# A change to a kernel

A Trainium2 kernel in raw Bass. Each change is traced through the code before it is run; then its result is given, and at the end why.

## The inputs

From the reference program:

~~~python
kernel_name = 'mk_decoder_preln_d2_seqx_r8_7fca3c'
~~~

The reference program's inputs, by name, type and shape:

~~~text
x: float32 [4, 256, 128]
ctx_1024: float32 [4, 256, 128]
mask_BxS2_ik0: int32 [4, 256]
L0_attn_wq: float32 [128, 128]
L0_attn_wk: float32 [128, 128]
L0_attn_wv: float32 [128, 128]
L0_xattn_Wq: float32 [128, 128]
L0_xattn_Wk: float32 [128, 128]
L0_xattn_Wv: float32 [128, 128]
L0_xattn_Wo: float32 [128, 128]
L0_xattn_W_bias: float32 [256, 256]
L0_ffn_w_gate: float32 [8, 128]
L0_ffn_w_in: float32 [8, 512, 128]
L0_ffn_w_out: float32 [8, 128, 512]
L1_attn_Wq: float32 [128, 128]
L1_attn_bq: float32 [128]
L1_attn_Wk: float32 [128, 128]
L1_attn_bk: float32 [128]
L1_attn_Wv: float32 [128, 128]
L1_attn_bv: float32 [128]
L1_attn_Wo: float32 [128, 128]
L1_attn_bo: float32 [128]
L1_xattn_WQ: float32 [128, 128]
L1_xattn_WK: float32 [128, 128]
L1_xattn_WV: float32 [128, 128]
L1_xattn_WO: float32 [128, 128]
L1_ffn_Wg: float32 [4, 128, 4]
L1_ffn_bg: float32 [4, 4]
L1_ffn_W1: float32 [4, 128, 512]
L1_ffn_b1: float32 [4, 512]
L1_ffn_W2: float32 [4, 512, 128]
L1_ffn_b2: float32 [4, 128]
~~~

## The kernel

This version passes the check below. Parts that the changes do not touch are left out, as marked.

~~~python
import concourse.bass as bass
from concourse import mybir
from contextlib import ExitStack
B, T, D = 4, 256, 128
H, DH = 16, 8
P = 128
NT = B * T // P
TPB = T // P
HALF = B * T // 2
HPG = 4
G = H // HPG
QUAD = P // HPG
MAXROW = 3 * DH
# ... lines 14 to 17 left out
class OwnOrder:
    def __init__(self, engine, semaphore):
        self.engine, self.semaphore, self.base, self.n = engine, semaphore, 0, 0
    def mark(self, instruction):
        instruction.then_inc(self.semaphore, 1)
        self.n += 1
    def wait(self):
        self.engine.wait_ge(self.semaphore, self.base + self.n)
    def step(self, instruction):
        self.mark(instruction)
        self.wait()
    def loop(self, i, per):
        self.outer, self.per = self.base + self.n, per
        self.base, self.n = i * per + self.outer, 0
    def end(self, count):
        assert self.n == self.per, self.n
        self.base, self.n = self.outer + count * self.per, 0
def decoder_kernel(nc, w, out, stop=99):
    f32, f32r, bf16 = mybir.dt.float32, mybir.dt.float32r, mybir.dt.bfloat16
    ALU, ACT, AX = mybir.AluOpType, mybir.ActivationFunctionType, mybir.AxisListType
    ds = bass.ds
    ctx = ExitStack()
    with ctx:
        def sb(name, shape, dt=f32):
            return ctx.enter_context(nc.sbuf_tensor(name, shape, dt))
        def sem(name):
            return ctx.enter_context(nc.semaphore(name))
        x = sb("x", [P, NT, D])
        ident = sb("ident", [P, P])
        identb = sb("identb", [P, P], bf16)
        trib = sb("trib", [P, 2, TPB, T], bf16)
        one_row = sb("one_row", [P, 1])
# ... lines 50 to 61 left out
        wx1 = sb("wx1", [P, 2, D])
# ... lines 63 to 67 left out
        selr = sb("selr", [P, 2, G, 2, P], f32r)
        mean_w = sb("mean_w", [P, P])
        halfs = sb("halfs", [P, NT])
        v1_tok = sb("v1_tok", [P, NT, D])
        k1hi = sb("k1hi", [P, B * T], f32r)
        k1lo = sb("k1lo", [P, B * T], f32r)
        maskf = sb("maskf", [P, NT])
# ... lines 75 to 86 left out
        v_tok = sb_early("v_tok", [P, NT, D])
# ... lines 88 to 94 left out
        stats = sb("stats", [P, NT, 6])
        mv = sb("mv", [P, NT, 2])
        rstd = sb("rstd", [P, NT])
        vare = sb("vare", [P, NT])
        xn = sb("xn", [P, NT, D])
        xnT = sb("xnT", [P, B * T])
        big = sb("big", [P, 8192])
        bigr = sb("bigr", [P, 8192], f32r)
        ps = ctx.enter_context(nc.psum_tensor("ps", [P, 8, 512], f32))
        w1f = wo0[:, 0:E1, :, :].rearrange("p e c d -> p e (c d)")
        w2f = wi0[:, 0:E1, :, :]
        sel = big[:, 4096:6144].rearrange("p (a g i m) -> p a g i m", a=2, g=G, i=2)
        qt1 = big[:, 0:2048].rearrange("p (a n) -> p a n", a=2)
# ... lines 108 to 118 stand in the diff
        den = big[:, 1024:2048]
        yT = big[:, 2048:3072]
        prod = big[:, 0:2048].rearrange("p (i e d) -> p i e d", i=2, e=E0)
        qkv = big[:, 0:1536].rearrange("p (i t c) -> p i t c", i=2, t=TPB)
        kc = big[:, 1536:2048].rearrange("p (i t c) -> p i t c", i=2, t=TPB)
        rv = big[:, 2048:3080].rearrange("p (i t c) -> p i t c", i=2, t=TPB)
        qT = big[:, 3080:4104].rearrange("p (i a c) -> p i a c", i=2, a=2)
        bd = big[:, 4104:4680].rearrange("p (a c) -> p a c", a=2)
        part = big[:, 4680:4968].rearrange("p (a c) -> p a c", a=2)
        comb = big[:, 4968:5256].rearrange("p (a c) -> p a c", a=2)
        att2 = big[:, 5256:5512].rearrange("p (a c) -> p a c", a=2)
# ... lines 130 to 137 left out
        oN = sb("oN", [P, TPB, D])
        odif = sb("odif", [P, TPB, D])
        vmean = sb("vmean", [P, B, D])
# ... lines 141 to 145 left out
        lsel = sb("lsel", [P, NT * E0])
        half_sum = sb("half_sum", [P, NT])
        dif = sb("dif", [P, NT * E0])
        cw = sb("cw", [P, NT * E0])
        cwr = sb("cwr", [P, NT * E0], f32r)
        cwhl = sb("cwhl", [P, 4, 2 * E1])
        sel_e = sb("sel_e", [2 * E1, E1, P])
        oNT = sb("oNT", [P, TPB, P])
        rs = sb("rs", [P, TPB, H])
        S = {}
        def s(name):
# ... lines 157 to 163 stand in the diff
                sp.dma_start(dst, src).then_inc(s("ld_" + name), 16)
            load("x", x[:, :, :], w["x"].rearrange("(n p) d -> p n d", p=P))
            load("ident", ident[:, :], w["ident"])
# ... lines 167 to 171 left out
            load("sel", one_row[:, :], w["one_row"])
            load("xa0", wx0[:, :, :], w["wx0"])
            load("xa0", wbiasT[:, :, :], w["wbiasT"])
# ... lines 175 to 181 left out
            load("at1", bo1[:, :], w["bo1"].partition_broadcast(P))
            load("at1", sincos[:, :, :], w["sincos"])
            load("at1", diag[:, :], w["diag"])
            load("at1", diag_h[:, :], w["diag_h"])
            load("xa1", wx1[:, :, :], w["wx1"])
            load("xa1", trib[:, :, :, :], w["tri"])
            load("xa1", identb[:, :], w["identb"])
            load("xa1", mask_i[:, :], w["mask"])
            load("ff1", wg1[:, :, :], w["wg1"])
            load("ff1", bg1[:, :, :], w["bg1"].partition_broadcast(P))
            load("ff1", b1[:, :, :], w["b1"])
# ... lines 193 to 201 stand in the diff
            if stop < 5:
                for n, c in (("ff0", 2), ("gate0", 2), ("at1", 7), ("xa1", 4), ("ff1", 6), ("w1", 2), ("xa0", 2), ("ctx", 2)):
                    sp.wait_ge(s("ld_" + n), 16 * c)
        @block.gpsimd
        def _(pool):
            own = OwnOrder(pool, s("pool_own"))
# ... lines 208 to 230 stand in the diff
                c = slice(hf * HALF, hf * HALF + HALF)
                pool.wait_ge(s("at0_rot"), 2 * (u + 1))
                pool.tensor_tensor(qt1[:, qk, c], qt1[:, qk, c], qt2[:, qk, c], ALU.add).then_inc(s("at0_sum"), 1)
                pool.wait_ge(s("at0_hi"), u + 1)
                pool.tensor_tensor(qlo[:, qk, c], qt1[:, qk, c], qhi[:, qk, c].bitcast(f32), ALU.subtract
                                   ).then_inc(s("at0_lo"), 1)
            pool.wait_ge(s("at0_vev"), 2)
            attention_values("at0", v_tok)
            pool.wait_ge(s("ctx_ek"), 1)
            pool.tensor_tensor(ekv[:, :, :, :], ek[:, :, :, :], ekv[:, :, :, :], ALU.mult).then_inc(s("ctx_ekv"), 1)
            if stop == 0:
                return
            layernorm("xa0")
            if stop == 1:
                return
            layernorm("ff0")
            pool.wait_ge(s("ld_w1"), 32)
            own.mark(pool.tensor_copy(w1hi[:, :, :], w1f))
            own.mark(pool.tensor_copy(w2hi[:, :, :, :], w2f))
            own.wait()
            own.mark(pool.tensor_tensor(w1lo[:, :, :], w1f, w1hi[:, :, :].bitcast(f32), ALU.subtract))
            pool.tensor_tensor(w2lo[:, :, :, :], w2f, w2hi[:, :, :, :].bitcast(f32), ALU.subtract).then_inc(s("w1split"), 1)
# ... lines 253 to 258 left out
            pool.wait_ge(s("at1_xn"), NT)
            pool.tensor_tensor(x[:, :, :], x[:, :, :], bo1[:, :].unsqueeze(1).broadcast_to([P, NT, D]), ALU.add
                               ).then_inc(s("at1_bo"), 1)
            for b in range(B):
# ... lines 263 to 266 left out
                for t in range(TPB):
                    for a in range(2):
                        last = pool.tensor_scalar(rv[:, i, t, a * D:a * D + D], qkv[:, i, t, 2 * D:3 * D],
                                                  sincos[:, t, a:a + 1], None, ALU.mult)
                last.then_inc(s("at1_rv"), 1)
                pool.wait_ge(s("at1_nrm"), b + 1)
                pool.tensor_scalar(kc[:, i, :, :], qkv[:, i, :, D:2 * D], -1.0, 1.0, ALU.mult, ALU.add
                                   ).then_inc(s("at1_kc"), 1)
            if stop == 3:
                return
            layernorm("xa1")
            attention_values("xa1", v1_tok)
            if stop == 4:
                return
            layernorm("ff1")
            cur = xnT
            def round_(r):
                for u in range(2 * E1):
                    U, hf = 2 * E1 * r + u, u // E1
                    c = slice(hf * HALF, hf * HALF + HALF)
                    pool.wait_ge(s("ff1_cmb"), 2 + U + 1)
                    pool.wait_ge(s("ff1_pad"), 2 + U)
                    pool.tensor_tensor(cur[:, c], cur[:, c], yw[:, u % 2, :], ALU.add).then_inc(s("ff1_pad"), 1)
            with pool.Fori(0, R1) as r:
                round_(r)
# ... lines 292 to 298 stand in the diff
            act.sem_inc(s("ff1_ctev"), 1)
# ... lines 300 to 306 stand in the diff
                b, jt = n // TPB, n % TPB
                act.wait_ge(s("ctx_pe"), n + 1)
                act.activation(ek[:, jt, b, :], ps[:, n, 0:D], ACT.Copy)
                act.activation(ekv[:, jt, b, :], ps[:, n, D:2 * D], ACT.Copy)
                act.activation(v1_tok[:, n, :], ps[:, n, 2 * D:3 * D], ACT.Copy).then_inc(s("ctx_ev"), 1)
            for hf in range(2):
                act.wait_ge(s("ctx_pe"), NT + hf + 1)
                act.activation(k1hi[:, hf * HALF:hf * HALF + HALF], ps[:, hf, :], ACT.Copy).then_inc(s("ctx_ev"), 1)
            evacuate_xnT("at0")
            for hf in range(2):
                act.wait_ge(s("at0_v"), hf + 1)
                act.activation(v_tok[:, 4 * hf:4 * hf + 4, :], ps[:, 4 + hf, :].rearrange("p (n d) -> p n d", d=D),
                               ACT.Copy).then_inc(s("at0_vev"), 1)
            for u in range(4):
                qk, hf = u % 2, u // 2
                c = slice(hf * HALF, hf * HALF + HALF)
                act.wait_ge(s("at0_sum"), u + 1)
                act.activation(qhi[:, qk, c], qt1[:, qk, c], ACT.Copy).then_inc(s("at0_hi"), 1)
            act.wait_ge(s("ctx_kd"), 1)
            act.activation(ek[:, :, :, :], ek[:, :, :, :], ACT.Exp).then_inc(s("ctx_ek"), 1)
# ... lines 327 to 361 stand in the diff
                act.activation(we0[:, 4 * k:4 * k + 4, :], ps[:, 4 + k, :].rearrange("p (e d) -> p e d", d=D),
                               ACT.Copy).then_inc(s("we_ev"), 1)
            if stop == 0:
                return
            evacuate_xnT("xa0")
# ... lines 367 to 385 left out
            act.wait_ge(s("at1_aT"), B)
# ... lines 387 to 391 left out
            for hf in range(2):
                act.wait_ge(s("xa1_q"), hf + 1)
                act.activation(qhi[:, 0, hf * HALF:hf * HALF + HALF], ps[:, hf, :], ACT.Copy).then_inc(s("xa1_hi"), 1)
# ... lines 395 to 398 left out
            def spread_weights(U, u):
                act.wait_ge(s("ff1_bcd"), U + 1)
                act.activation(cwb[:, u % 8, :], ps[:, 6, :], ACT.Copy).then_inc(s("ff1_cwb"), 1)
            def gelus(U, u):
                for c in range(FC):
# ... lines 404 to 406 left out
                    act.activation(gel[:, c, :], ps[:, c, :], ACT.Gelu_apprx_tanh,
                                   bias=b1[:, u % E1, c:c + 1]).then_inc(s("ff1_gel"), 1)
# ... lines 409 to 411 left out
            def gate_rows(Hf, hf):
                act.wait_ge(s("ff1_ct"), Hf + 1)
                act.activation(cwT[:, hf, :], ps[0:2 * E1, 7, :], ACT.Copy).then_inc(s("ff1_ctev"), 1)
# ... lines 415 to 432 left out
            with act.Fori(0, R1 - 1) as r:
# ... lines 434 to 436 left out
        def _(dve):
            own = OwnOrder(dve, s("dve_own"))
            v = nc.vector
            for L in ("at0", "xa1"):
# ... lines 441 to 447 stand in the diff
                own.wait()
                for n in range(NT):
# ... lines 450 to 457 stand in the diff
            dve.wait_ge(s("ld_x"), 16)
            dve.wait_ge(s("ld_sel"), 32)
            own.mark(v.tensor_copy(selr[:, :, :, :, :], sel))
            layernorm("at0")
            dve.wait_ge(s("ctx_ev"), NT)
            m01, m23, mk = (big[:, n * 256:n * 256 + 256].rearrange("p (k d) -> p k d", k=TPB) for n in (16, 17, 18))
            own.mark(v.tensor_tensor(m01, ek[:, :, 0, :], ek[:, :, 1, :], ALU.max))
            own.mark(v.tensor_tensor(m23, ek[:, :, 2, :], ek[:, :, 3, :], ALU.max))
            own.wait()
            own.step(v.tensor_tensor(mk, m01, m23, ALU.max))
# ... lines 468 to 471 left out
            dve.wait_ge(s("ctx_ev"), NT + 2)
            for hf in range(2):
                c = slice(hf * HALF, hf * HALF + HALF)
                v.tensor_tensor(k1lo[:, c], ps[:, hf, :], k1hi[:, c].bitcast(f32), ALU.subtract).then_inc(s("ctx_lo"), 1)
            dve.wait_ge(s("ctx_vm"), 1)
            v.tensor_copy(vmean[:, :, :], ps[:, 2, :].rearrange("p (b d) -> p b d", b=B)).then_inc(s("ctx_lo"), 1)
            dve.wait_ge(s("ld_rope"), 16)
            for u in range(4):
                qk, hf = u % 2, u // 2
                c = slice(hf * HALF, hf * HALF + HALF)
                for part_, dst in ((0, qt1), (1, qt2)):
                    dve.wait_ge(s("at0_qk"), 2 * u + part_ + 1)
                    v.tensor_tensor(dst[:, qk, c].rearrange("p (b t) -> p b t", b=2),
                                    ps[:, 2 * qk + part_, :].rearrange("p (b t) -> p b t", b=2),
                                    rope[:, part_:part_ + 1, :].broadcast_to([P, 2, T]), ALU.mult
                                    ).then_inc(s("at0_rot"), 1)
# ... lines 488 to 534 stand in the diff
                dve.sem_inc(s("final"), 2)
            if stop == 0:
                return finish()
            layernorm("xa0")
            for hf in range(2):
                c = slice(hf * HALF, hf * HALF + HALF)
                dve.wait_ge(s("xa0_eq"), hf + 1)
                dve.wait_ge(s("xa0_dn"), hf + 1)
                own.step(v.scalar_tensor_tensor(den[:, c], eq[:, c], 1.0, ps[:, 1, :], ALU.add, ALU.mult))
                own.step(v.reciprocal(den[:, c], den[:, c]))
                v.tensor_tensor(yT[:, c], ps[:, 2, :], den[:, c], ALU.mult).then_inc(s("xa0_y"), 1)
                dve.wait_ge(s("xa0_o"), hf + 1)
                xb = x[:, 4 * hf:4 * hf + 4, :]
                v.tensor_tensor(xb, xb, ps[:, 3, :].rearrange("p (n d) -> p n d", d=D), ALU.add).then_inc(s("xa0_res"), 1)
# ... lines 549 to 592 left out
            def project(b):
                i = b % 2
                for t in range(TPB):
                    n = TPB * b + t
                    dve.wait_ge(s("at1_qkv"), n + 1)
                    v.tensor_tensor(qkv[:, i, t, :], ps[:, n % 2, 0:3 * D], bqkv1[:, :, :].rearrange("p a d -> p (a d)"),
                                    ALU.add).then_inc(s("at1_qe"), 1)
# ... lines 600 to 602 left out
                v.tensor_tensor(heads, heads, mxq[:, i, 0:TPB, :].unsqueeze(3).broadcast_to([P, TPB, 2 * H, DH]),
                                ALU.subtract).then_inc(s("at1_sub"), 1)
            project(0)
            for b in range(B):
# ... lines 607 to 618 left out
                v.tensor_scalar(qT[:, i, 1, :], ps[:, 6, 0:T], -1.0, 1.0, ALU.mult, ALU.add).then_inc(s("at1_qTe"), 1)
# ... lines 620 to 628 left out
                for t in range(TPB):
# ... lines 630 to 641 left out
                    v.tensor_tensor(att[:, t, :], att2[:, 0, :], att2[:, 1, :], ALU.add).then_inc(s("at1_att"), 1)
            dve.wait_ge(s("at1_bo"), 1)
            for hf in range(2):
                dve.wait_ge(s("at1_wo"), hf + 1)
                xb = x[:, 4 * hf:4 * hf + 4, :]
                own.mark(v.tensor_tensor(xb, xb, ps[:, hf, :].rearrange("p (n d) -> p n d", d=D), ALU.add))
            if stop == 3:
                return finish()
            layernorm("xa1")
            dve.wait_ge(s("ld_xa1"), 64)
            own.mark(v.tensor_scalar(maskf[:, :], mask_i[:, :], 0, None, ALU.not_equal))
            own.wait()
            for hf in range(2):
                c = slice(hf * HALF, hf * HALF + HALF)
                dve.wait_ge(s("xa1_hi"), hf + 1)
# ... lines 657 to 663 stand in the diff
            dve.wait_ge(s("ld_ff1"), 6 * 16)
            own.step(v.tensor_copy(sel_er[:, :, :], sel_e[:, :, :]))
            cur = xnT
            def split_cur(hf):
                c = slice(hf * HALF, hf * HALF + HALF)
                own.step(v.tensor_copy(xhi[:, c], cur[:, c]))
                v.tensor_tensor(xlo[:, c], cur[:, c], xhi[:, c].bitcast(f32), ALU.subtract).then_inc(s("ff1_xs"), 1)
            def gate_a(Hf, r):
                dve.wait_ge(s("ff1_lg"), Hf + 1)
                gates_before(ps[:, 7, 0:4 * E1].rearrange("p (n e) -> p n e", e=E1),
                             bg1[:, ds(r, 1), :].broadcast_to([P, 4, E1]), tie1[:, :, :], 4, E1
                             ).then_inc(s("ff1_dif"), 1)
            def gate_b(Hf):
# ... lines 677 to 682 left out
                v.tensor_tensor(cwhl[:, :, E1:2 * E1], c3, r3.bitcast(f32), ALU.subtract).then_inc(s("ff1_cwd"), 1)
# ... lines 684 to 693 left out
            def combine(U, u):
# ... lines 695 to 697 left out
                v.scalar_tensor_tensor(yw[:, u % 2, :], ps[:, 4 + u % 2, :], b2[:, u % E1:u % E1 + 1], cwb[:, u, :],
                                       ALU.add, ALU.mult).then_inc(s("ff1_cmb"), 1)
# ... lines 700 to 725 left out
            with dve.Fori(0, R1 - 1) as r:
                own.loop(r, per)
                round_(r, False)
                own.end(R1 - 1)
            round_(R1 - 1, True)
            for hf in range(2):
                dve.wait_ge(s("fin_T"), hf + 1)
                xb = x[:, 4 * hf:4 * hf + 4, :]
                v.tensor_tensor(xb, xb, ps[:, hf, :].rearrange("p (n d) -> p n d", d=D), ALU.add).then_inc(s("final"), 1)
# ... lines 735 to 748 stand in the diff
                          ).then_inc(s("ctx_pe"), 1)
            for hf in range(2):
                pe.wait_ge(s("ctx_ev"), hf + 1)
                pe.matmul(ps[:, hf, :], wctx[:, 3, :], ctxT[:, hf * HALF:hf * HALF + HALF], start=True, stop=True
                          ).then_inc(s("ctx_pe"), 1)
            pe.wait_ge(s("const"), 5)
            pe.wait_ge(s("ctx_ev"), NT)
            for b in range(B):
                for k in range(TPB):
                    last = pe.matmul(ps[:, 2, b * D:b * D + D], mean_w[:, :], v1_tok[:, TPB * b + k, :],
# ... lines 759 to 764 left out
            for hf in range(2):
                pe.wait_ge(s("at0_xnT"), hf + 1)
                c = slice(hf * HALF, hf * HALF + HALF)
# ... lines 768 to 771 left out
                for n in range(4):
                    tile = 4 * hf + n
                    last = pe.matmul(ps[:, 4 + hf, n * D:n * D + D], xnT[:, tile * P:tile * P + P], w0[:, 4, :],
# ... lines 775 to 862 stand in the diff
            pe.wait_ge(s("ld_ff0"), 32)
            for e in range(E0):
                for c in range(F0 // P):
# ... lines 866 to 870 left out
            transpose_xn("xa0")
# ... lines 872 to 924 left out
            for b in range(B):
# ... lines 926 to 940 left out
                for a in range(2):
                    for t in range(TPB):
                        keys = (qkv[:, i, t, D:2 * D], kc[:, i, t, :])[a]
# ... lines 944 to 961 left out
            pe.wait_ge(s("at1_aTe"), B)
# ... lines 963 to 996 left out
            def up(U, u):
                u = u % (2 * E1)
                hf, e = u // E1, u % E1
                if e == 0:
                    pe.wait_ge(s("ff1_ctev"), 1 + U // E1 + 1 if isinstance(U, int) else 0) if False else None
# ... lines 1002 to 1056 left out
def shape_constants():
# ... lines 1058 to 1062 left out
    pair = (np.arange(D) % DH) // 2
# ... lines 1064 to 1066 left out
    for g in range(G):
        for j in range(HPG):
            for d in range(DH):
                src = (HPG * g + j) * DH + d
# ... lines 1071 to 1131 left out
~~~

## The check

Each version is built for the chip and then run in the instruction-level simulator with its race detector on. The run must end, and the outputs must be finite and agree with the reference within bounds. A version can fail by a data race, a semaphore race, a deadlock, NaN or inf, wrong values, a read of memory that it has not written, or a refusal by the build. The simulator fills memory that was never written with NaN and refuses most reads of bytes that still belong to an earlier tile.

## Change 1, to the kernel above

~~~diff
--- before.py
+++ after.py
@@ -108,11 +108,13 @@
         qt2 = big[:, 2048:4096].rearrange("p (a n) -> p a n", a=2)
         qhi = bigr[:, 0:2048].rearrange("p (a n) -> p a n", a=2)
         qlo = bigr[:, 2048:4096].rearrange("p (a n) -> p a n", a=2)
-        stack = bigr[:, 4096:8192].rearrange("p (i a g t) -> p i a g t", i=2, a=2, g=G)
-        vaug = sb("vaug", [P, 2, TPB, H, QUAD])
-        nmax = sb("nmax", [P, 2, TPB, G, P])
-        prob = big[:, 4096:6144].rearrange("p (s k t) -> p s k t", s=4, k=TPB)
-        oT = big[:, 6144:8192].rearrange("p (i g t) -> p i g t", i=2, g=G)
+        qs = sb("qs", [P, G, T], f32r)
+        ks = sb("ks", [P, G, T], f32r)
+        km = bigr[:, 4096:8192].rearrange("p (h t) -> p h t", h=H)
+        vaug = sb("vaug", [P, TPB, H, QUAD])
+        nmax = sb("nmax", [P, TPB, G, P])
+        prob = big[:, 0:4096].rearrange("p (s k t) -> p s k t", s=8, k=TPB)
+        oT = big[:, 6144:7168].rearrange("p (g t) -> p g t", g=G)
         gt, eqt = (xn[:, n:n + 4, :].rearrange("p n d -> p (n d)") for n in (0, 4))
         we0 = big[:, 7168:8192].rearrange("p (e d) -> p e d", e=E0)
         eq = big[:, 0:1024]
@@ -157,7 +159,27 @@
             if name not in S:
                 S[name] = sem(name)
             return S[name]
+        LAYERS = ("at0", "xa0", "ff0", "at1", "xa1", "ff1")
         block = ctx.enter_context(nc.Block())
+        def wait(engine, semaphore, value):
+            if not isinstance(value, int) or value > 0:
+                engine.wait_ge(semaphore, value)
+        def there(b):
+            return not isinstance(b, int) or b >= 0
+        def pipelined(engine, step):
+            def batch(b, first, follow):
+                for k in range(H):
+                    if not first:
+                        step(H + k, b - 1, follow)
+                    step(k, b, follow)
+            for k in range(H // 2, H):
+                step(k, -1, True)
+            batch(0, True, True)
+            with engine.Fori(1, B - 1) as b:
+                batch(b, False, True)
+            batch(B - 1, False, False)
+            for k in range(H, 2 * H):
+                step(k, B - 1, None)
         @block.sync
         def _(sp):
             def load(name, dst, src):
@@ -193,9 +215,27 @@
             load("ff1", b2[:, :], w["b2"])
             load("ff1", tie1[:, :, :], w["tie1"].partition_broadcast(P))
             load("ff1", sel_e[:, :, :], w["sel_e"])
+            def attention_keys(L):
+                def keys(b, g):
+                    if g % 2 == 0:
+                        sp.wait_ge(s(L + "_ksev"), 1 + 2 * b + g // 2 + 1)
+                        sp.sem_inc(s("keys_stacked"), 1)
+                    sp.wait_ge(s(L + "_s"), H * b + HPG * g + HPG)
+                    for j in range(HPG):
+                        rows = slice(QUAD * j, QUAD * j + QUAD)
+                        sp.dma_start(km[rows, HPG * g + j, :].bitcast(f32), ks[rows, g, :].bitcast(f32)
+                                     ).then_inc(s(L + "_km%d" % g), 16)
+                for g in range(G):
+                    keys(0, g)
+                with sp.Fori(1, B) as b:
+                    for g in range(G):
+                        keys(b, g)
+            attention_keys("at0")
             sp.wait_ge(s("we_pe"), E0)
             load("w1", w1f, w["w1"])
             load("w1", w2f, w["w2"])
+            if stop >= 4:
+                attention_keys("xa1")
             sp.wait_ge(s("final"), 2)
             sp.dma_start(out.rearrange("(n p) d -> p n d", p=P), x[:, :, :]).then_inc(s("stored"), 16)
             sp.wait_ge(s("stored"), 16)
@@ -208,23 +248,23 @@
             pool.sem_inc(s("ff1_pad"), 2)
             pool.memset(halfs[:, :], -0.5).then_inc(s("const"), 1)
             pool.memset(mean_w[:, :], 1.0 / T).then_inc(s("const"), 1)
-            pool.memset(nmax[:, :, :, :, :], 0.0).then_inc(s("const"), 1)
-            pool.memset(vaug[:, :, :, :, :], 0.0).then_inc(s("const"), 1)
-            pool.wait_ge(s("const"), 4)
-            pool.memset(vaug[:, :, :, :, DH:DH + 1], 1.0).then_inc(s("const"), 1)
+            pool.memset(nmax[:, :, :, :], 0.0).then_inc(s("const"), 1)
+            pool.memset(vaug[:, :, :, :], 0.0).then_inc(s("const"), 1)
+            pool.memset(km[:, :, :].bitcast(f32), 0.0).then_inc(s("const"), 1)
             pool.wait_ge(s("const"), 5)
+            pool.memset(vaug[:, :, :, DH:DH + 1], 1.0).then_inc(s("const"), 1)
+            pool.wait_ge(s("const"), 6)
             def layernorm(L):
-                pool.wait_ge(s(L + "_mv"), NT)
+                pool.wait_ge(s("ln_mv"), NT * (LAYERS.index(L) + 1))
                 own.step(pool.tensor_scalar(vare[:, :], mv[:, :, 1], LN_EPS, None, ALU.add))
-                pool.tensor_tensor(rstd[:, :], vare[:, :], halfs[:, :], ALU.pow).then_inc(s(L + "_rstd"), 1)
+                pool.tensor_tensor(rstd[:, :], vare[:, :], halfs[:, :], ALU.pow).then_inc(s("ln_rstd"), 1)
             def attention_values(L, vals):
-                with pool.Fori(0, B // 2) as pair:
-                    for i in range(2):
-                        b = 2 * pair + i
-                        pool.wait_ge(s(L + "_pv"), H * b + H)
-                        pool.tensor_copy(vaug[:, i, :, :, 0:DH],
-                                         vals[:, ds(TPB * b, TPB), :].rearrange("p k (h d) -> p k h d", d=DH)
-                                         ).then_inc(s(L + "_vaug"), 1)
+                with pool.Fori(0, B) as b:
+                    for g in range(G):
+                        pool.wait_ge(s(L + "_pv"), G * b + g + 1)
+                        pool.tensor_copy(vaug[:, :, HPG * g:HPG * g + HPG, 0:DH],
+                                         vals[:, ds(TPB * b, TPB), HPG * DH * g:HPG * DH * (g + 1)]
+                                         .rearrange("p k (h d) -> p k h d", d=DH)).then_inc(s(L + "_vaug"), 1)
             layernorm("at0")
             for u in range(4):
                 qk, hf = u % 2, u // 2
@@ -292,7 +332,8 @@
         @block.scalar
         def _(act):
             for L in ("at0", "xa1"):
-                act.sem_inc(s(L + "_stkev"), 2)
+                act.sem_inc(s(L + "_qsev"), 1)
+                act.sem_inc(s(L + "_ksev"), 1)
                 act.sem_inc(s(L + "_exp"), 2)
                 act.sem_inc(s(L + "_oT"), 1)
             act.sem_inc(s("ff1_gel"), 4)
@@ -300,7 +341,7 @@
             act.sem_inc(s("ff1_cwb"), 1)
             def evacuate_xnT(L):
                 for hf in range(2):
-                    act.wait_ge(s(L + "_xT"), hf + 1)
+                    act.wait_ge(s("ln_xT"), 2 * LAYERS.index(L) + hf + 1)
                     act.activation(xnT[:, hf * HALF:hf * HALF + HALF], ps[:, 6 + hf, :], ACT.Copy
                                    ).then_inc(s(L + "_xnT"), 1)
             for n in range(NT):
@@ -327,35 +368,41 @@
             act.wait_ge(s("ctx_bd"), 1)
             act.activation(expbT[:, :, :], expbT[:, :, :], ACT.Exp).then_inc(s("ctx_ek"), 1)
             def attention(L, causal):
-                with act.Fori(0, B // 2) as pair:
-                    for i in range(2):
-                        b = 2 * pair + i
-                        for n in range(4):
-                            side, gg = n % 2, n // 2
-                            act.wait_ge(s(L + "_stk"), 4 * b + n + 1)
-                            dst = stack[:, i, side, 2 * gg:2 * gg + 2, :]
-                            src = ps[:, 6 + side, :].rearrange("p (g t) -> p g t", g=2)
-                            if side:
-                                act.activation(dst, src, ACT.Identity, bias=one_row[:, :]).then_inc(s(L + "_stkev"), 1)
-                            else:
-                                act.activation(dst, src, ACT.Copy).then_inc(s(L + "_stkev"), 1)
-                        for h in range(H):
-                            hh = H * b + h
-                            act.wait_ge(s(L + "_s"), hh + 1)
-                            act.wait_ge(s(L + "_pv"), hh + 32 - 3)
-                            act.activation(prob[:, h % 4, :, :],
-                                           ps[:, 2 + h % 2, :].rearrange("p (k t) -> p k t", k=TPB),
+                def stacked_keys(b, gg):
+                    act.wait_ge(s(L + "_kstk"), 2 * b + gg + 1)
+                    for g in (2 * gg, 2 * gg + 1):
+                        wait(act, s(L + "_km%d" % g), 16 * HPG * b)
+                    act.activation(ks[:, 2 * gg:2 * gg + 2, :], ps[:, 7, :].rearrange("p (g t) -> p g t", g=2),
+                                   ACT.Identity, bias=one_row[:, :]).then_inc(s(L + "_ksev"), 1)
+                def stacked_queries(b, gg):
+                    act.wait_ge(s(L + "_qstk"), 2 * b + gg + 1)
+                    act.activation(qs[:, 2 * gg:2 * gg + 2, :], ps[:, 6, :].rearrange("p (g t) -> p g t", g=2),
+                                   ACT.Copy).then_inc(s(L + "_qsev"), 1)
+                def step(k, b, follow):
+                    if 6 <= k < H + 6:
+                        h = k - 6
+                        if there(b):
+                            act.wait_ge(s(L + "_s"), H + H * b + h + 1)
+                            if h % HPG == 0:
+                                act.wait_ge(s(L + "_pv"), G + G * b + h // HPG - 1)
+                            act.activation(prob[:, h % 8, :, :], ps[:, 2 + h % 2, :].rearrange("p (k t) -> p k t", k=TPB),
                                            ACT.Exp, scale=DH ** -0.5).then_inc(s(L + "_exp"), 1)
-                            if h in (9, 15):
-                                gg = 0 if h == 9 else 1
-                                act.wait_ge(s(L + "_pv"), H * b + 32 + 8 * gg + 8)
-                                act.activation(oT[:, i, 2 * gg:2 * gg + 2, :],
-                                               ps[:, 4, :].rearrange("p (g t) -> p g t", g=2), ACT.Copy
-                                               ).then_inc(s(L + "_oT"), 1)
-                        if causal:
-                            act.wait_ge(s(L + "_onT"), b + 1)
-                            act.activation(oNT[:, :, :], ps[:, 5, 0:TPB * P].rearrange("p (t n) -> p t n", t=TPB),
-                                           ACT.Copy).then_inc(s(L + "_onTev"), 1)
+                    if k == 6 and there(b):
+                        stacked_queries(b, 1)
+                    if k == H - 2 and follow:
+                        stacked_queries(b + 1, 0)
+                    if k in (H - 8, H - 2) and follow:
+                        stacked_keys(b + 1, int(k == H - 2))
+                    if k in (16, 24) and there(b):
+                        gg = k // 8 - 2
+                        act.wait_ge(s(L + "_pv"), G + G * b + 2 * gg + 2)
+                        act.activation(oT[:, 2 * gg:2 * gg + 2, :], ps[:, 4, :].rearrange("p (g t) -> p g t", g=2),
+                                       ACT.Copy).then_inc(s(L + "_oT"), 1)
+                    if causal and k == 28 and there(b):
+                        act.wait_ge(s(L + "_onT"), b + 1)
+                        act.activation(oNT[:, :, :], ps[:, 7, 0:TPB * P].rearrange("p (t n) -> p t n", t=TPB),
+                                       ACT.Copy).then_inc(s(L + "_onTev"), 1)
+                pipelined(act, step)
             attention("at0", False)
             for k in range(2):
                 act.wait_ge(s("we_pe"), 4 * (k + 1))
@@ -441,7 +488,7 @@
                 dve.sem_inc(s(L + "_red"), 2)
                 dve.sem_inc(s(L + "_mrg"), 1)
                 dve.sem_inc(s(L + "_on"), 1)
-                dve.sem_inc(s(L + "_res"), 1)
+                dve.sem_inc(s(L + "_res"), TPB)
             dve.sem_inc(s("ff1_glo"), 4)
             dve.sem_inc(s("ff1_cmb"), 2)
             def layernorm(L):
@@ -450,8 +497,8 @@
                     own.mark(v.bn_stats(stats[:, n, :], x[:, n, :]))
                 own.wait()
                 for n in range(NT):
-                    v.bn_aggr(mv[:, n, :], stats[:, n, :]).then_inc(s(L + "_mv"), 1)
-                dve.wait_ge(s(L + "_rstd"), 1)
+                    v.bn_aggr(mv[:, n, :], stats[:, n, :]).then_inc(s("ln_mv"), 1)
+                dve.wait_ge(s("ln_rstd"), LAYERS.index(L) + 1)
                 for n in range(NT):
                     v.tensor_scalar(xn[:, n, :], x[:, n, :], mv[:, n, 0:1], rstd[:, n:n + 1], ALU.subtract, ALU.mult
                                     ).then_inc(s(L + "_xn"), 1)
@@ -488,47 +535,50 @@
             dve.wait_ge(s("ld_xa0"), 32)
             v.tensor_tensor(expbT[:, :, :], wbiasT[:, :, :], wbiasT[:, :, :], ALU.subtract).then_inc(s("ctx_bd"), 1)
             def attention(L, causal):
-                with dve.Fori(0, B // 2) as pair:
-                    own.loop(pair, 2 * (TPB * 3 if causal else TPB * 2))
-                    for i in range(2):
-                        b = 2 * pair + i
-                        for k in range(H + 2):
-                            if k < H:
-                                dve.wait_ge(s(L + "_mx"), H * b + k + 1)
-                                g, j = k // HPG, k % HPG
-                                col = QUAD * j + MAXROW
-                                v.tensor_reduce(nmax[:, i, :, g, col:col + 1],
-                                                ps[:, k % 2, :].rearrange("p (t k) -> p t k", t=TPB), AX.X, ALU.max,
-                                                negate=True).then_inc(s(L + "_red"), 1)
-                            if k >= 5 and (k - 5) % 4 == 0:
-                                g = (k - 5) // 4
-                                dve.wait_ge(s(L + "_t"), G * b + g + 1)
-                                q = stack[:, i, 0, g, :]
-                                v.tensor_tensor(q, ps[:, 5, 0:T], q.bitcast(f32), ALU.add).then_inc(s(L + "_mrg"), 1)
-                        for t in range(TPB):
-                            dve.wait_ge(s(L + "_o"), TPB * b + t + 1)
-                            o = ps[:, 7, :].rearrange("p (h c) -> p h c", c=QUAD)
-                            own.step(v.reciprocal(rs[:, t, :].unsqueeze(2), o[:, :, DH:DH + 1]))
-                            on = v.tensor_tensor(oN[:, t, :].rearrange("p (h d) -> p h d", d=DH), o[:, :, 0:DH],
-                                                 rs[:, t, :].unsqueeze(2).broadcast_to([P, H, DH]), ALU.mult)
-                            if causal:
-                                own.step(on)
-                                own.step(v.tensor_tensor(odif[:, t:t + 1, :], vmean[:, ds(b, 1), :], oN[:, t:t + 1, :],
-                                                         ALU.subtract))
-                                v.scalar_tensor_tensor(oN[:, t, :], odif[:, t, :], maskf[:, ds(TPB * b + t, 1)],
-                                                       oN[:, t, :], ALU.mult, ALU.add).then_inc(s(L + "_on"), 1)
-                            else:
-                                on.then_inc(s(L + "_on"), 1)
-                                dve.wait_ge(s(L + "_on"), 1 + TPB * b + t + 1)
-                                xb = x[:, ds(TPB * b + t, 1), :]
-                                own.mark(v.tensor_tensor(xb, xb, oN[:, t:t + 1, :], ALU.add))
+                def step(k, b, follow):
+                    if not there(b):
+                        return
+                    if k < H:
+                        dve.wait_ge(s(L + "_mx"), H * b + k + 1)
+                        g, j = k // HPG, k % HPG
+                        col = QUAD * j + MAXROW
+                        v.tensor_reduce(nmax[:, :, g, col:col + 1],
+                                        ps[:, k % 2, :].rearrange("p (t k) -> p t k", t=TPB), AX.X, ALU.max,
+                                        negate=True).then_inc(s(L + "_red"), 1)
+                    if k in (5, 9, 13, 17):
+                        g = (k - 5) // 4
+                        dve.wait_ge(s(L + "_t"), G * b + g + 1)
+                        v.tensor_tensor(qs[:, g, :], ps[:, 5, 0:T], qs[:, g, :].bitcast(f32), ALU.add
+                                        ).then_inc(s(L + "_mrg"), 1)
+                    if k in (25, 26):
+                        t = k - 25
+                        dve.wait_ge(s(L + "_o"), TPB * b + t + 1)
+                        o = ps[:, 7, :].rearrange("p (h c) -> p h c", c=QUAD)
+                        v.reciprocal(rs[:, t, :].unsqueeze(2), o[:, :, DH:DH + 1]).then_inc(s(L + "_rs"), 1)
+                        dve.wait_ge(s(L + "_rs"), TPB * b + t + 1)
+                        on = v.tensor_tensor(oN[:, t, :].rearrange("p (h d) -> p h d", d=DH), o[:, :, 0:DH],
+                                             rs[:, t, :].unsqueeze(2).broadcast_to([P, H, DH]), ALU.mult)
                         if causal:
-                            dve.wait_ge(s(L + "_wo"), b + 1)
-                            xb = x[:, ds(TPB * b, TPB), :]
-                            v.tensor_tensor(xb, xb, ps[:, 6, 0:TPB * D].rearrange("p (t d) -> p t d", t=TPB), ALU.add
-                                            ).then_inc(s(L + "_res"), 1)
-                    own.end(B // 2)
-            dve.wait_ge(s("const"), 5)
+                            on.then_inc(s(L + "_on1"), 1)
+                            dve.wait_ge(s(L + "_on1"), TPB * b + t + 1)
+                            v.tensor_tensor(odif[:, t:t + 1, :], vmean[:, ds(b, 1), :], oN[:, t:t + 1, :],
+                                            ALU.subtract).then_inc(s(L + "_odif"), 1)
+                            dve.wait_ge(s(L + "_odif"), TPB * b + t + 1)
+                            v.scalar_tensor_tensor(oN[:, t, :], odif[:, t, :], maskf[:, ds(TPB * b + t, 1)],
+                                                   oN[:, t, :], ALU.mult, ALU.add).then_inc(s(L + "_on"), 1)
+                        else:
+                            on.then_inc(s(L + "_on"), 1)
+                            dve.wait_ge(s(L + "_on"), 1 + TPB * b + t + 1)
+                            xb = x[:, ds(TPB * b + t, 1), :]
+                            v.tensor_tensor(xb, xb, oN[:, t:t + 1, :], ALU.add).then_inc(s(L + "_res"), 1)
+                    if causal and k == 29:
+                        dve.wait_ge(s(L + "_wo"), b + 1)
+                        xb = x[:, ds(TPB * b, TPB), :]
+                        v.tensor_tensor(xb, xb, ps[:, 7, 0:TPB * D].rearrange("p (t d) -> p t d", t=TPB), ALU.add
+                                        ).then_inc(s(L + "_res"), TPB)
+                pipelined(dve, step)
+                dve.wait_ge(s(L + "_res"), TPB * B + TPB)
+            dve.wait_ge(s("const"), 6)
             attention("at0", False)
             def finish():
                 own.wait()
@@ -657,7 +707,6 @@
                 v.tensor_tensor(qlo[:, 0, c], ps[:, hf, :], qhi[:, 0, c].bitcast(f32), ALU.subtract
                                 ).then_inc(s("xa1_lo"), 1)
             attention("xa1", True)
-            dve.wait_ge(s("xa1_res"), 1 + B)
             if stop == 4:
                 return finish()
             layernorm("ff1")
@@ -735,14 +784,15 @@
         @block.tensor
         def _(pe):
             for L in ("at0", "xa1"):
-                pe.sem_inc(s(L + "_pv"), 32)
+                pe.sem_inc(s(L + "_pv"), G)
+                pe.sem_inc(s(L + "_s"), H)
             pe.sem_inc(s("ff1_dn"), 2)
             def transpose_xn(L):
                 for n in range(NT):
                     pe.wait_ge(s(L + "_xn"), n + 1)
                     last = pe.transpose(ps[:, 6 + n // 4, (n % 4) * P:(n % 4) * P + P], xn[:, n, :], ident[:, :])
                     if n % 4 == 3:
-                        last.then_inc(s(L + "_xT"), 1)
+                        last.then_inc(s("ln_xT"), 1)
             pe.wait_ge(s("ld_ctx"), 32)
             for n in range(NT):
                 pe.matmul(ps[:, n, 0:3 * D], ctxT[:, n * P:n * P + P], wctx[:, 0:3, :], start=True, stop=True
@@ -775,88 +825,95 @@
                                      start=True, stop=True)
                 last.then_inc(s("at0_v"), 1)
             def attention(L, causal, k_hi, k_lo):
-                def stacks(b, i):
-                    pe.wait_ge(s(L + "_on"), TPB * b + 1)
+                def stack(side, b, gg, bank, hi, lo, done):
+                    for gl in range(2):
+                        o = ps[:, bank, gl * T:gl * T + T]
+                        pe.matmul(o, selr[:, side, 2 * gg + gl, 0, :], hi[:, ds(b * T, T)], start=True, stop=False)
+                        last = pe.matmul(o, selr[:, side, 2 * gg + gl, 1, :], lo[:, ds(b * T, T)],
+                                         start=False, stop=True)
+                    last.then_inc(done, 1)
+                def stack_queries(b, gg):
+                    pe.wait_ge(s(L + "_qsev"), 2 * b + gg + 1)
+                    stack(0, b, gg, 6, qhi[:, 0, :], qlo[:, 0, :], s(L + "_qstk"))
+                def stack_keys(b, gg):
+                    pe.wait_ge(s(L + "_ksev"), 2 * b + gg + 1)
+                    wait(pe, s(L + "_on"), 1 + TPB * (b - 2 + gg))
                     if causal:
-                        pe.wait_ge(s(L + "_res"), b + 1)
-                    for n in range(4):
-                        side, gg = n % 2, n // 2
-                        hi, lo = ((qhi[:, 0, :], qlo[:, 0, :]), (k_hi, k_lo))[side]
-                        pe.wait_ge(s(L + "_stkev"), 4 * b + n + 1)
-                        for gl in range(2):
-                            o = ps[:, 6 + side, gl * T:gl * T + T]
-                            pe.matmul(o, selr[:, side, 2 * gg + gl, 0, :], hi[:, ds(b * T, T)], start=True, stop=False)
-                            last = pe.matmul(o, selr[:, side, 2 * gg + gl, 1, :], lo[:, ds(b * T, T)],
-                                             start=False, stop=True)
-                        last.then_inc(s(L + "_stk"), 1)
-                def rows(a, i, side, h):
-                    j = h % HPG
-                    return stack[QUAD * j:QUAD * j + QUAD, i, side, h // HPG, a]
-                with pe.Fori(0, B // 2) as pair:
-                    for i in range(2):
-                        b = 2 * pair + i
-                        stacks(b, i)
-                        for k in range(H + 8):
-                            if k < H:
-                                h = k
-                                if h % 8 == 0:
-                                    pe.wait_ge(s(L + "_stkev"), 2 + 4 * b + 2 + h // 4)
-                                pe.wait_ge(s(L + "_red"), H * b + h + 1)
-                                for t in range(TPB):
-                                    o = ps[:, h % 2, t * T:t * T + T]
-                                    last = pe.matmul(o, rows(slice(t * P, t * P + P), i, 0, h), rows(slice(0, T), i, 1, h),
-                                                     start=True, stop=not causal)
-                                    if causal:
-                                        last = pe.matmul(o, identb[:, :], trib[:, 0, t, :], start=False, stop=True)
-                                last.then_inc(s(L + "_mx"), 1)
-                            if k >= 5 and (k - 5) % 4 == 0 and (k - 5) // 4 < G:
-                                g = (k - 5) // 4
-                                pe.wait_ge(s(L + "_red"), 2 + H * b + HPG * g + HPG)
-                                pe.wait_ge(s(L + "_mrg"), G * b + g + 1)
-                                for t in range(TPB):
-                                    last = pe.transpose(ps[:, 5, t * P:t * P + P], nmax[:, i, t, g, :], ident[:, :])
-                                last.then_inc(s(L + "_t"), 1)
-                            if 6 <= k < H + 6:
-                                h = k - 6
-                                if h % HPG == 0:
-                                    pe.wait_ge(s(L + "_mrg"), 1 + G * b + h // HPG + 1)
-                                pe.wait_ge(s(L + "_exp"), H * b + h + 1)
-                                for t in range(TPB):
-                                    o = ps[:, 2 + h % 2, t * T:t * T + T]
-                                    last = pe.matmul(o, rows(slice(t * P, t * P + P), i, 1, h), rows(slice(0, T), i, 0, h),
-                                                     start=True, stop=not causal)
-                                    if causal:
-                                        last = pe.matmul(o, identb[:, :], trib[:, 1, t, :], start=False, stop=True)
-                                last.then_inc(s(L + "_s"), 1)
-                            if k >= 8:
-                                h = k - 8
-                                g, j = h // HPG, h % HPG
-                                if h == 0:
-                                    pe.wait_ge(s(L + "_vaug"), b + 1)
-                                if h % 8 == 0:
-                                    pe.wait_ge(s(L + "_oT"), TPB * b + h // 8 + 1)
-                                pe.wait_ge(s(L + "_exp"), 2 + H * b + h + 1)
-                                for t in range(TPB):
-                                    last = pe.matmul(ps[QUAD * j:QUAD * j + QUAD, 4, (g % 2) * T:(g % 2) * T + T],
-                                                     vaug[:, i, t, h, :], prob[:, h % 4, t, :],
-                                                     start=(t == 0), stop=(t == TPB - 1))
-                                last.then_inc(s(L + "_pv"), 1)
+                        wait(pe, s(L + "_res"), TPB + TPB * (b - 2 + gg))
+                    stack(1, b, gg, 7, k_hi, k_lo, s(L + "_kstk"))
+                def step(k, b, follow):
+                    now = there(b)
+                    if k < H and now:
+                        h = k
+                        if h % HPG == 0:
+                            pe.wait_ge(s(L + "_km%d" % (h // HPG)), 16 * HPG * (b + 1))
+                        if h % 8 == 0:
+                            pe.wait_ge(s(L + "_qsev"), 1 + 2 * b + h // 8 + 1)
+                        pe.wait_ge(s(L + "_red"), H * b + h + 1)
+                        for t in range(TPB):
+                            o = ps[:, h % 2, t * T:t * T + T]
+                            last = pe.matmul(o, qs[:, h // HPG, t * P:t * P + P], km[:, h, :], start=True, stop=not causal)
+                            if causal:
+                                last = pe.matmul(o, identb[:, :], trib[:, 0, t, :], start=False, stop=True)
+                        last.then_inc(s(L + "_mx"), 1)
+                    if k in (5, 9, 13, 17) and now:
+                        g = (k - 5) // 4
+                        pe.wait_ge(s(L + "_red"), 2 + H * b + HPG * g + HPG)
+                        pe.wait_ge(s(L + "_mrg"), G * b + g + 1)
+                        for t in range(TPB):
+                            last = pe.transpose(ps[:, 5, t * P:t * P + P], nmax[:, t, g, :], ident[:, :])
+                        last.then_inc(s(L + "_t"), 1)
+                    if 6 <= k < H + 6 and now:
+                        h = k - 6
+                        if h % HPG == 0:
+                            pe.wait_ge(s(L + "_mrg"), 1 + G * b + h // HPG + 1)
+                        pe.wait_ge(s(L + "_exp"), H * b + h + 1)
+                        for t in range(TPB):
+                            o = ps[:, 2 + h % 2, t * T:t * T + T]
+                            last = pe.matmul(o, km[:, h, t * P:t * P + P], qs[:, h // HPG, :], start=True, stop=not causal)
+                            if causal:
+                                last = pe.matmul(o, identb[:, :], trib[:, 1, t, :], start=False, stop=True)
+                        last.then_inc(s(L + "_s"), 1)
+                    if k in (11, 15, 19, 23) and now:
+                        g = (k - 11) // 4
+                        pe.wait_ge(s(L + "_vaug"), G * b + g + 1)
+                        if g % 2 == 0:
+                            pe.wait_ge(s(L + "_oT"), TPB * b + g // 2 + 1)
+                        pe.wait_ge(s(L + "_exp"), 2 + H * b + HPG * g + HPG)
+                        for t in range(TPB):
+                            for j in range(HPG):
+                                h = HPG * g + j
+                                last = pe.matmul(ps[QUAD * j:QUAD * j + QUAD, 4, (g % 2) * T:(g % 2) * T + T],
+                                                 vaug[:, t, h, :], prob[:, h % 8, t, :],
+                                                 start=(t == 0), stop=(t == TPB - 1))
+                        last.then_inc(s(L + "_pv"), 1)
+                    if k == 6 and now:
+                        stack_queries(b, 1)
+                    if k == H - 2 and follow:
+                        stack_queries(b + 1, 0)
+                    if k in (H - 8, H - 2) and follow:
+                        stack_keys(b + 1, int(k == H - 2))
+                    if k == 25 and now:
                         pe.wait_ge(s(L + "_oT"), 1 + 2 * b + 2)
+                    if k in (25, 26) and now:
+                        t = k - 25
+                        pe.wait_ge(s(L + "_ksev"), 1 + 2 * b + {True: 5, False: 4, None: 2}[follow])
+                        pe.wait_ge(s(L + "_on"), TPB * b + t + 1)
+                        for g in range(G):
+                            last = pe.transpose(ps[:, 7, g * P:g * P + P], oT[:, g, t * P:t * P + P], ident[:, :])
+                        last.then_inc(s(L + "_o"), 1)
+                    if causal and k == 28 and now:
+                        pe.wait_ge(s(L + "_on"), 1 + TPB * b + TPB)
                         for t in range(TPB):
-                            pe.wait_ge(s(L + "_on"), TPB * b + t + 1)
-                            for g in range(G):
-                                last = pe.transpose(ps[:, 7, g * P:g * P + P], oT[:, i, g, t * P:t * P + P], ident[:, :])
-                            last.then_inc(s(L + "_o"), 1)
-                        if causal:
-                            pe.wait_ge(s(L + "_on"), 1 + TPB * b + TPB)
-                            for t in range(TPB):
-                                last = pe.transpose(ps[:, 5, t * P:t * P + P], oN[:, t, :], ident[:, :])
-                            last.then_inc(s(L + "_onT"), 1)
-                            pe.wait_ge(s(L + "_onTev"), b + 1)
-                            for t in range(TPB):
-                                last = pe.matmul(ps[:, 6, t * D:t * D + D], oNT[:, t, :], wx1[:, 1, :],
-                                                 start=True, stop=True)
-                            last.then_inc(s(L + "_wo"), 1)
+                            last = pe.transpose(ps[:, 7, t * P:t * P + P], oN[:, t, :], ident[:, :])
+                        last.then_inc(s(L + "_onT"), 1)
+                    if causal and k == 29 and now:
+                        pe.wait_ge(s(L + "_onTev"), b + 1)
+                        for t in range(TPB):
+                            last = pe.matmul(ps[:, 7, t * D:t * D + D], oNT[:, t, :], wx1[:, 1, :],
+                                             start=True, stop=True)
+                        last.then_inc(s(L + "_wo"), 1)
+                pipelined(pe, step)
             pe.wait_ge(s("at0_lo"), 4)
             pe.wait_ge(s("at0_vev"), 2)
             attention("at0", False, qhi[:, 1, :], qlo[:, 1, :])
~~~

### Trace

1. Hunks in order.
- Views: `stack` gives way to `qs`, `ks` (new f32r tiles) and `km` (bigr 4096:8192). `vaug` and `nmax` lose their double buffer. `prob` becomes 8 slots at big 0:4096, and `oT` becomes single at big 6144:7168.
- Helpers `LAYERS`, `wait`, `there`, `pipelined`.
- SP: `attention_keys`, 32-row DMAs from `ks` to `km`, semaphores `_km0..3`, `keys_stacked`.
- Pool: `km` memset, `const` reaching 6, shared `ln_mv`/`ln_rstd`, `vaug` copied per group.
- ACT: initial counts, `ln_xT`, separate query and key evacuation (banks 6, 7), shifted exp, `oT`, `oNT` from bank 7.
- DVE: `_res` starts at TPB, new `_rs`, `_on1`, `_odif`; the residual reads bank 7.
- The `xa1_res` wait is removed and replaced by one inside `attention`.
- PE: `_pv` starts at 4, `_s` at 16; the steps are software-pipelined over batches.

2. Space. `vaug` and `nmax` each go from 8 KiB to 4 KiB per partition. `qs` and `ks` add 4×256×4 = 4 KiB each. The growth is zero.

3. Driver. B=4, H=16. The prelude runs k=8..15 with b=-1, so only keys(0,0) at k=8 and queries(0,0) plus keys(0,1) at k=14. `batch(0, True, True)` follows. The loop takes b=1 and 2, each k running step(16+k, b-1) then step(k, b). Then `batch(3, False, False)`, then tail steps 16..31 with None. ACT, DVE and PE have the same order.

4. Constants. Memsets halfs, mean_w, nmax, vaug and km make five; `pool.wait_ge(s("const"), 5)` precedes the ones memset, the sixth. PE's unchanged wait for 5 covers `mean_w`, since all five zero-stage memsets must finish for it. DVE waits for 6 before touching `nmax`. The bitcast memset writes four-byte SBUF words, legal on Pool.

5. Can a `km` DMA overwrite keys still being read? SP waits `_s >= 16b+4g+4`. With 16 preloaded, b=1, g=0 needs four real second-score heads of batch 0, and those follow the same heads' first scores on PE. The Trainium skill's TensorE page says matmuls complete in program order, so both readers are done. For b=0 the wait passes at once, but `_ksev >= 2` needs an ACT evacuation, hence PE, hence `at0_lo` from Pool after its `const` wait of 6. The memset is therefore ordered first.

6. DMA counts. Each group gets four DMAs of +16 per batch; PE waits 64(b+1), the full total. Batch b+1's DMAs start only after batch b's scores, which come after that PE wait, so no later increment can fill an earlier count. This satisfies the DMA page's warning about two transfers sharing a semaphore. ACT waits `_km >= 64b` for both groups before rewriting `ks`.

7. `qs` is single. Queries(b+1,0) are stacked at k=14; second scores of heads 0..7 ended at k=13. Queries(b,1) are stacked at k=6, after step 22 of b-1, while heads 8..15 ended at step 21. ACT writes only after `_qstk`, which PE raises after those reads. First scores wait `1+2b+h//8+1`: for b=1, h=8 that is 5, the initial 1 plus four evacuations. Correct. DVE's merge of g=3 at step 17 precedes score head 12 by `_mrg`.

8. `prob`. Head h reuses the slot of h-8, group g-2. ACT waits `4+4b+g-1`; b=0, g=2 gives 5, one real `_pv`. b=1, g=0 gives 7, three real ones, through group 2 of batch 0. That covers heads 8..11, the slots to be reused. PE waits `2+16b+4g+4` exps before each group. In at0 `prob` overlies `qt1` and `qt2`, and PE enters only after `at0_lo` reaches 4, past all readers.

9. Bank 4: all four quadrants receive a start at t=0 before any t=1 matmul. Does one start wipe another? The PSUM page puts the cleared zone at bank × quadrant, and each j has its own quadrant. Group g+1 starts after group g is complete. `oT` evacuation is awaited at even g. The next `oT` write, at step 16, needs `_pv` of group 1, issued after the earlier output transposes at PE steps 25 and 26.

10. Bank 7 has most users. In batch b the order is keys(b+1,0) at k=8, outputs of b-1 at k=9 and 10, `oN` transpose at 12, `wo` at 13, keys(b+1,1) at 14.
- Outputs wait `_ksev`: loop b=1, step(25,0): 1+0+5 = 6, initial plus five evacuations through keys(2,0). step(25,2) with False: 9; tail step(25,3): 1+6+2 = 9. All eight evacuations exist.
- keys(2,0): `_on >= 1+2*0`; keys(2,1): `1+2*1` = 3, batch 0 read. Causal: `_res >= 2+2` = 4, batch 0 residual read.

11. The tail lacks keys(4,1). What holds output (3,0) off bank 7 while DVE reads `wo` of batch 2? No direct `_res` wait stands there. DVE reads it at step(29,2), k=13 of batch 3. Later DVE raises `_mrg` for g=3 at step 17, and PE's step 18 waits `1+12+3+1`. VectorE is strict FIFO in the skill, so the earlier read is finished. This closes indirectly.

12. `vaug` single: Pool waits `_pv >= 4b+g+1`; b=1, g=0 gives 5, batch 0 group 0 consumed. PE waits `_vaug >= 4b+g+1`. The shapes [P,2,4,8] match. `nmax` for group 3 is rewritten at k=12, after its transpose at step 17 (k=1).

13. DVE same-engine reads: `rs` by `_rs`, `oN` by `_on1`, `odif` by `_odif`, each at `TPB*b+t+1`; the at0 residual by `_on` at 1+. Layernorm reads `x` after `_res >= 10`: initial 2 plus 8 in both variants. The removed `own.loop` takes its matching `own.end` with it.

14. Deadlock? PE step 25 needs ACT steps 24 and keys at k=8, both earlier. PE 26 needs DVE 25; between them DVE needs only mx 9 and transpose g=1, which PE issues before 26. PE 29 needs ACT 28, one slot earlier. ACT k=14 needs `_km2` and `_km3` of batch b, whose DMAs need score head 15 of b-1 at k=5. No cycle appears.

15. Layer names: pool layers run at0, xa0, ff0, (at1), xa1, ff1, as in `LAYERS`. The at1 calls, and any left-out wait on an old name, are not shown.

16. `km` zeros are set once, yet xa1 needs them again after xa0, ff0 and at1. Does anything write bigr 4096:8192 between? The printed views put only `qhi`, `qlo` and `km` in bigr; lines 130-137 are left out. No printed writer disturbs the off-blocks.

17. Weighing: no printed fault stands. The riskiest access is the new `km` DMA and its reuse, closed by `sp.wait_ge(s(L + "_s"), H * b + HPG * g + HPG)` with `16 * HPG * (b + 1)` on PE. Remaining doubt lies in an unseen user of bigr, which would give wrong values, and in the semaphore total. The forecast is a pass.

Verdict before the run: it passes the check (chance of passing: 79 in 100).

### Result

The version passed the check.

## Why change 1 passed

A near version failed with a data race:

~~~text
RaceCondition: Serialization hazard (Pool instruction with Q7 core 0 reading SBUF partitions 32-47 then Pool instruction with Q7 core 2 reading SBUF partitions 32-47): the earlier instruction is Pool instruction #23 and engine Pool is only synchronized with Pool instructions through #21 when the current instruction issues; two Q7 cores both reading, or both writing, the same 16 SBUF partitions at the same time can corrupt data and hang the Pool engine (seen on trn2 hardware). Make the Pool engine wait for the earlier instruction's completion before it issues the current one.
Earlier instruction:
[cut]
~~~

From that version to this one (the hunks that bear on the fault; 4 others are left out):

~~~diff
--- before.py
+++ after.py
@@ -216,7 +216,25 @@
             load("ff1", tie1[:, :, :], w["tie1"].partition_broadcast(P))
             load("ff1", sel_e[:, :, :], w["sel_e"])
+            def attention_keys(L):
+                def keys(b, g):
+                    if g % 2 == 0:
+                        sp.wait_ge(s(L + "_ksev"), 1 + 2 * b + g // 2 + 1)
+                        sp.sem_inc(s("keys_stacked"), 1)
+                    sp.wait_ge(s(L + "_s"), H * b + HPG * g + HPG)
+                    for j in range(HPG):
+                        rows = slice(QUAD * j, QUAD * j + QUAD)
+                        sp.dma_start(km[rows, HPG * g + j, :].bitcast(f32), ks[rows, g, :].bitcast(f32)
+                                     ).then_inc(s(L + "_km%d" % g), 16)
+                for g in range(G):
+                    keys(0, g)
+                with sp.Fori(1, B) as b:
+                    for g in range(G):
+                        keys(b, g)
+            attention_keys("at0")
             sp.wait_ge(s("we_pe"), E0)
             load("w1", w1f, w["w1"])
             load("w1", w2f, w["w2"])
+            if stop >= 4:
+                attention_keys("xa1")
             sp.wait_ge(s("final"), 2)
             sp.dma_start(out.rearrange("(n p) d -> p n d", p=P), x[:, :, :]).then_inc(s("stored"), 16)
@@ -241,19 +259,11 @@
                 own.step(pool.tensor_scalar(vare[:, :], mv[:, :, 1], LN_EPS, None, ALU.add))
                 pool.tensor_tensor(rstd[:, :], vare[:, :], halfs[:, :], ALU.pow).then_inc(s("ln_rstd"), 1)
-            def attention_operands(L, vals):
-                def group(b, g):
-                    pool.wait_ge(s(L + "_ksev"), 1 + 2 * b + g // 2 + 1)
-                    pool.wait_ge(s(L + "_s"), H * b + HPG * g + HPG)
-                    for j in range(HPG):
-                        rows = slice(QUAD * j, QUAD * j + QUAD)
-                        last = pool.tensor_copy(km[rows, HPG * g + j, :], ks[rows, g, :])
-                    last.then_inc(s(L + "_km"), 1)
-                    pool.wait_ge(s(L + "_pv"), G * b + g + 1)
-                    pool.tensor_copy(vaug[:, :, HPG * g:HPG * g + HPG, 0:DH],
-                                     vals[:, ds(TPB * b, TPB), HPG * DH * g:HPG * DH * (g + 1)]
-                                     .rearrange("p k (h d) -> p k h d", d=DH)).then_inc(s(L + "_vaug"), 1)
+            def attention_values(L, vals):
                 with pool.Fori(0, B) as b:
                     for g in range(G):
-                        group(b, g)
+                        pool.wait_ge(s(L + "_pv"), G * b + g + 1)
+                        pool.tensor_copy(vaug[:, :, HPG * g:HPG * g + HPG, 0:DH],
+                                         vals[:, ds(TPB * b, TPB), HPG * DH * g:HPG * DH * (g + 1)]
+                                         .rearrange("p k (h d) -> p k h d", d=DH)).then_inc(s(L + "_vaug"), 1)
             layernorm("at0")
             for u in range(4):
~~~

The place most likely to break is the move of `ks` rows into the block-diagonal `km`. Here SP does it: `sp.dma_start(km[rows, HPG * g + j, :].bitcast(f32), ks[rows, g, :].bitcast(f32))`, and Pool's `attention_values` copies only `vaug[:, ...]` from `vals[:, ...]`, both starting at partition 0.

In the near version Pool ran `pool.tensor_copy(km[rows, HPG * g + j, :], ks[rows, g, :])` for j = 0..3, then the full-height `vaug` copy, with no wait on the copies' completion; `_pv` does not provide one. Cores count from the operand's start partition. For j = 1 the start is 32, so core 0 reads 32-47; in the 128-partition `vaug` copy core 2 reads 32-47. That matches the message, so #23 is likely the j = 1 copy and the later instruction likely the first `vaug` copy.

The rule on two cores reading the same 16 partitions comes from the message. The GPSIMD page adds that consecutive Pool instructions are no barrier between cores. With the DMA no Pool core reads `ks`. The DMAs are ordered by `_ksev`, `_s` and the four `_km%d` counts of 64 per batch.

On a chip. No chip run of this version is shown, and a pass in the simulator leaves that open.

The trace in hindsight. The forecast was right. Recounts hold: 64(b+1) in step 6, `_pv` of 5 and 7 in step 8, `_ksev` of 6 and 9 in step 10, `_mrg` of 17 in step 11, `_res` of 10 in step 13.

Steps 5 and 6 decided it, closing the DMA's reuse of `km` and its counts. The trace ranked that access riskiest but never asked about Pool's cores: for the `vaug` copy step 12 checked only `_pv`, `_vaug` and shapes, though every printed Pool attention copy starts at partition 0.

Steps 15 and 16 rested on left-out lines; the pass settles, for the simulator, the layer order and the unseen users of `bigr`.

To carry over. When a change copies a block of partitions on Pool, work out which Q7 core touches which 16 partitions from each operand's start partition, and look for a completion wait before a Pool instruction with a different start.
